# A change to a kernel

A Trainium2 kernel in Tile for eight cores. Each change is traced through the code before it is run; then its result is given, and at the end why.

## The inputs

From the reference program:

~~~python
kernel_name = 'mk_prb_d1_jaxref_r4_92fa31'
~~~

The reference program's inputs, by name, type and shape, before any split over the cores:

~~~text
L0_attn_x: bfloat16 [2, 1024, 512]
L0_attn_Wq: bfloat16 [512, 512]
L0_attn_Wk: bfloat16 [512, 512]
L0_attn_Wv: bfloat16 [512, 512]
L0_attn_Wo: bfloat16 [512, 512]
L0_ffn_router_weight: bfloat16 [8, 512]
L0_ffn_e_score_correction_bias: bfloat16 [8]
L0_ffn_gate_w: bfloat16 [8, 352, 512]
L0_ffn_up_w: bfloat16 [8, 352, 512]
L0_ffn_down_w: bfloat16 [8, 512, 352]
L0_ffn_shared_gate_w: bfloat16 [704, 512]
L0_ffn_shared_up_w: bfloat16 [704, 512]
L0_ffn_shared_down_w: bfloat16 [512, 704]
~~~

## The kernel

This version passes the check below.

~~~python
import concourse.bass as bass
from concourse import masks, mybir
BF = mybir.dt.bfloat16
F32 = mybir.dt.float32
ALU = mybir.AluOpType
ACTF = mybir.ActivationFunctionType
AX = mybir.AxisListType
GROUPS = [list(range(8))]
T = 1024
NT = 8
D = 512
KB = 4
E = 8
IE = 88
IS = 176
FH = E * IE + IS
NF = 7
HD = 32
def input_shard_spec():
    q = ("core_b", "hbm")
    return {
        "L0_attn_x": ("core_a", None, None),
        "L0_attn_Wq": (q, None),
        "L0_attn_Wk": (q, None),
        "L0_attn_Wv": (q, None),
        "L0_attn_Wo": (None, q),
        "L0_ffn_gate_w": (None, q, None),
        "L0_ffn_up_w": (None, q, None),
        "L0_ffn_down_w": (None, None, q),
        "L0_ffn_shared_gate_w": (q, None),
        "L0_ffn_shared_up_w": (q, None),
        "L0_ffn_shared_down_w": (None, q),
    }
def frows(t):
    return min(128, FH - 128 * t)
def kernel(tc, ins, outs):
    nc = tc.nc
    out = outs[0]
    x = ins["L0_attn_x"][0]
    cwD = nc.dram_tensor("cw_bounce", [E, T], BF)
    from contextlib import ExitStack
    with ExitStack() as st:
        cst = st.enter_context(tc.sbuf_pool(name="cst", bufs=1))
        big = st.enter_context(tc.sbuf_pool(name="big", bufs=1))
        wk = st.enter_context(tc.sbuf_pool(name="wk", bufs=3))
        pp = st.enter_context(tc.sbuf_pool(name="pp", bufs=4))
        ps = st.enter_context(tc.psum_pool(name="ps", bufs=1))
        def mm(shape, dt=F32, name="mm"):
            return ps.tile(shape, dt, name=name, tag="mm", bufs=4)
        def sp(shape, name="sp"):
            return ps.tile(shape, F32, name=name, tag="sp", bufs=2)
        xs = big.tile([128, NT, D], BF, name="xs")
        xv = x.rearrange("(t p) f -> p t f", p=128)
        for i in range(4):
            nc.sync.dma_start(out=xs[:, 2 * i:2 * i + 2, :], in_=xv[:, 2 * i:2 * i + 2, :])
        wqkv = big.tile([128, 3, D], BF, name="wqkv")
        for i, n in enumerate(("Wq", "Wk", "Wv")):
            nc.scalar.dma_start(out=wqkv[:, i, :], in_=ins["L0_attn_" + n][:, :])
        rw = cst.tile([E, D], BF, name="rw")
        nc.scalar.dma_start(out=rw[:], in_=ins["L0_ffn_router_weight"][:, :])
        bias_b = cst.tile([128, E], BF, name="bias_b")
        nc.scalar.dma_start(out=bias_b[:], in_=ins["L0_ffn_e_score_correction_bias"][:].partition_broadcast(128))
        def load_rows(name, shname):
            w = big.tile([128, NF, D], BF, name="nat_" + name)
            flat = ins["L0_ffn_" + name][:, :, :].rearrange("e i d -> (e i) d")
            nc.sync.dma_start(out=w[:, 0:5, :], in_=flat[0:640].rearrange("(t p) d -> p t d", p=128))
            nc.sync.dma_start(out=w[0:64, 5, :], in_=flat[640:704])
            sh = ins["L0_ffn_" + shname]
            nc.sync.dma_start(out=w[64:128, 5, :], in_=sh[0:64, :])
            nc.sync.dma_start(out=w[0:112, 6, :], in_=sh[64:176, :])
            return w
        gn = load_rows("gate_w", "shared_gate_w")
        un = load_rows("up_w", "shared_up_w")
        wo = big.tile([128, KB, 128], BF, name="wo")
        nc.sync.dma_start(out=wo[:], in_=ins["L0_attn_Wo"][:, :].rearrange("(b p) f -> p b f", p=128))
        dn = big.tile([128, KB, FH], BF, name="dn")
        dw = ins["L0_ffn_down_w"]
        for b in range(KB):
            nc.sync.dma_start(
                out=dn[:, b, 0:E * IE].rearrange("p (e j) -> p e j", e=E),
                in_=dw[:, 128 * b:128 * b + 128, :].rearrange("e p j -> p e j"))
        nc.sync.dma_start(out=dn[:, :, E * IE:FH],
                          in_=ins["L0_ffn_shared_down_w"][:, :].rearrange("(b p) f -> p b f", p=128))
        ident = cst.tile([128, 128], BF, name="ident")
        masks.make_identity(nc, ident[:])
        mhalf = cst.tile([128, NT], F32, name="mhalf")
        nc.gpsimd.memset(mhalf[:], -0.5)
        gtie = cst.tile([128, NT, 4], F32, name="gtie")
        etie = cst.tile([128, NT, E], F32, name="etie")
        ezer = cst.tile([128, NT, E], F32, name="ezer")
        nc.gpsimd.iota(etie[:], pattern=[[0, NT], [1, E]], base=0, channel_multiplier=0,
                       allow_small_or_imprecise_dtypes=True)
        nc.gpsimd.tensor_scalar(out=gtie[:], in0=etie[:, :, 0:4], scalar1=-2.0 ** -22, scalar2=None, op0=ALU.mult)
        nc.gpsimd.tensor_scalar(out=ezer[:], in0=etie[:], scalar1=-1e-30, scalar2=None, op0=ALU.mult)
        nc.gpsimd.tensor_scalar(out=etie[:], in0=etie[:], scalar1=-2.0 ** -22, scalar2=1.0, op0=ALU.mult, op1=ALU.add)
        ones = cst.tile([128, 32], BF, name="ones")
        nc.vector.memset(ones[:], 1.0)
        neg1 = cst.tile([128, 128], BF, name="neg1")
        nc.vector.memset(neg1[:], -1.0)
        mA = cst.tile([128, 4, 128], BF, name="mA")
        mB = cst.tile([128, 32], BF, name="mB")
        tA = cst.tile([128, 4, 128], BF, name="tA")
        tB = cst.tile([128, 32], BF, name="tB")
        i32 = cst.tile([128, 32], BF, name="i32")
        for tl in (mA, tA):
            nc.gpsimd.memset(tl[:].rearrange("p a b -> p (a b)").bitcast(F32), 0.0)
        nc.gpsimd.memset(mB[:], -30000.0)
        nc.gpsimd.memset(tB[:], -30000.0)
        for g in range(4):
            r = slice(32 * g, 32 * g + 32)
            nc.gpsimd.affine_select(out=mB[r, :], in_=mB[r, :], pattern=[[1, 32]], compare_op=ALU.is_ge,
                                    fill=0.0, base=0, channel_multiplier=-1)
            nc.gpsimd.affine_select(out=tB[r, :], in_=tB[r, :], pattern=[[-1, 32]], compare_op=ALU.is_ge,
                                    fill=0.0, base=0, channel_multiplier=1)
        def build_masks():
            with nc.allow_low_precision("sums of a one and zeros"):
                nc.vector.tensor_reduce(out=i32[:], in_=ident[:].rearrange("p (g c) -> p c g", g=4), axis=AX.X,
                                        op=ALU.add)
            for b in range(4):
                nc.vector.tensor_copy(mA[:, b, 32 * b:32 * b + 31], i32[:, 1:32])
                nc.vector.tensor_copy(tA[:, b, 32 * b + 1:32 * b + 32], i32[:, 0:31])
                if b > 0:
                    nc.vector.tensor_copy(mA[:, b, 0:32 * b], i32[:, 0:1].broadcast_to([128, 32 * b]))
                if b < 3:
                    nc.vector.tensor_copy(tA[:, b, 32 * b + 32:128], i32[:, 31:32].broadcast_to([128, 96 - 32 * b]))
        qT = big.tile([128, T], BF, name="qT")
        kT = big.tile([128, T], BF, name="kT")
        vS = big.tile([128, NT, 128], BF, name="vS")
        mx = big.tile([128, NT, 128], BF, name="mx")
        nc.gpsimd.memset(mx[:].rearrange("p a b -> p (a b)").bitcast(F32), 0.0)
        mT = big.tile([128, T], BF, name="mT")
        order = tc.manual_schedule(engines={mybir.EngineType.PE})
        st.enter_context(order)
        wT = big.tile([128, 3, KB, 128], BF, name="wT")
        woT = big.tile([128, D], BF, name="woT")
        rwT = cst.tile([128, KB, E], BF, name="rwT")
        pt = mm([128, KB, E], BF, "pt")
        for k in range(KB):
            nc.tensor.transpose(pt[:, k, :], rw[:, 128 * k:128 * k + 128], ident[0:E, 0:E])
        nc.scalar.copy(rwT[:], pt[:])
        pt = mm([128, 2, KB, 128], BF, "pt")
        for i in range(2):
            for k in range(KB):
                nc.tensor.transpose(pt[:, i, k, :], wqkv[:, i, 128 * k:128 * k + 128], ident[:])
        nc.scalar.copy(wT[:, 0:2], pt[:])
        pt = mm([128, KB, 128], BF, "pt")
        for k in range(KB):
            nc.tensor.transpose(pt[:, k, :], wqkv[:, 2, 128 * k:128 * k + 128], ident[:])
        nc.scalar.copy(wT[:, 2], pt[:])
        xnT = big.tile([128, KB, T], BF, name="xnT")
        mv = cst.tile([128, NT, 2], F32, name="mv")
        rstd = cst.tile([128, NT], F32, name="rstd")
        lg = sp([128, 2, 512], "lg")[:, 0, 0:NT * E].rearrange("p (t e) -> p t e", e=E)
        def ln_stats(t0):
            for t in (t0, t0 + 1):
                stt = wk.tile([128, 6], F32, name="stt")
                nc.vector.bn_stats(stt[:], xs[:, t, :])
                nc.vector.bn_aggr(mv[:, t, :], stt[:])
            ts = slice(t0, t0 + 2)
            nc.vector.tensor_scalar(out=rstd[:, ts], in0=mv[:, ts, 1], scalar1=1e-5, scalar2=None, op0=ALU.add)
            nc.gpsimd.tensor_tensor(rstd[:, ts], rstd[:, ts], mhalf[:, ts], ALU.pow)
        def ln_tile(t):
            xn = wk.tile([128, D], BF, name="xn")
            nc.vector.tensor_scalar(out=xn[:], in0=xs[:, t, :], scalar1=mv[:, t, 0:1], scalar2=rstd[:, t:t + 1],
                                    op0=ALU.subtract, op1=ALU.mult)
            pt = mm([128, KB, 128], BF, "pt")
            for k in range(KB):
                nc.tensor.transpose(pt[:, k, :], xn[:, 128 * k:128 * k + 128], ident[:])
            nc.scalar.copy(xnT[:, :, 128 * t:128 * t + 128], pt[:])
        def proj_qk(i, n):
            cs = slice(512 * n, 512 * n + 512)
            qp = mm([128, 512], F32, "qp")
            for k in range(KB):
                nc.tensor.matmul(qp[:], lhsT=wT[:, i, k, :], rhs=xnT[:, k, cs], start=(k == 0), stop=(k == KB - 1))
            if i == 0:
                nc.scalar.mul(qT[:, cs], qp[:], HD ** -0.5)
            else:
                nc.vector.tensor_copy(kT[:, cs], qp[:])
        def proj_v(n):
            vp = mm([128, 4, 128], F32, "vp")
            for t in range(4):
                for k in range(KB):
                    nc.tensor.matmul(vp[:, t, :], lhsT=xnT[:, k, 512 * n + 128 * t:512 * n + 128 * t + 128],
                                     rhs=wT[:, 2, k, :], start=(k == 0), stop=(k == KB - 1))
            nc.scalar.copy(vS[:, 4 * n:4 * n + 4, :], vp[:])
        def router(t):
            for k in range(KB):
                nc.tensor.matmul(lg[:, t, :], lhsT=xnT[:, k, 128 * t:128 * t + 128], rhs=rwT[:, k, :],
                                 start=(k == 0), stop=(k == KB - 1))
        for t0 in range(0, NT, 2):
            ln_stats(t0)
            ln_tile(t0)
            ln_tile(t0 + 1)
            if t0 == 4:
                proj_qk(0, 0)
        for t in range(NT):
            router(t)
        proj_qk(1, 0)
        proj_v(0)
        proj_qk(0, 1)
        proj_qk(1, 1)
        proj_v(1)
        build_masks()
        CWB = big.tile([128, NF - 1, T], BF, name="CWB")
        nc.gpsimd.memset(CWB[64:128, 5, :].bitcast(F32), 1.001937866210938)
        R3 = [128, NT, E]
        score = cst.tile(R3, F32, name="score")
        nc.scalar.activation(score[:], lg[:], ACTF.Tanh, scale=0.5)
        nc.vector.tensor_scalar(out=score[:], in0=score[:], scalar1=0.5, scalar2=0.5, op0=ALU.mult, op1=ALU.add)
        sfc = cst.tile(R3, F32, name="sfc")
        nc.vector.tensor_tensor(sfc[:], score[:], bias_b[:].unsqueeze(1).broadcast_to(R3), ALU.add)
        sft = cst.tile(R3, F32, name="sft")
        nc.vector.tensor_tensor(sft[:], sfc[:], etie[:], ALU.mult)
        def top2(v, n, nm):
            sh = [128, NT, n]
            m1 = wk.tile([128, NT], F32, name=nm + "m1")
            nc.vector.tensor_reduce(out=m1[:], in_=v[:], axis=AX.X, op=ALU.max)
            o1 = wk.tile(sh, F32, name=nm + "o1")
            nc.vector.tensor_tensor(o1[:], v[:], m1[:].unsqueeze(2).broadcast_to(sh), ALU.is_equal)
            nc.vector.scalar_tensor_tensor(out=o1[:], in0=o1[:], scalar=-3e38, in1=v[:], op0=ALU.mult, op1=ALU.add)
            m2 = wk.tile([128, NT], F32, name=nm + "m2")
            nc.vector.tensor_reduce(out=m2[:], in_=o1[:], axis=AX.X, op=ALU.max)
            sl = wk.tile(sh, F32, name=nm + "s")
            nc.vector.tensor_tensor(sl[:], v[:], m2[:].unsqueeze(2).broadcast_to(sh), ALU.is_ge)
            return sl
        gsum = cst.tile([128, NT, 4], F32, name="gsum")
        sv = sfc[:].rearrange("p t (g s) -> p t g s", s=2)
        nc.vector.tensor_tensor(gsum[:], sv[:, :, :, 0], sv[:, :, :, 1], ALU.add)
        gab = cst.tile([128, NT, 4], F32, name="gab")
        nc.vector.scalar_tensor_tensor(out=gab[:], in0=gsum[:], scalar=-1.0, in1=gsum[:], op0=ALU.mult, op1=ALU.max)
        nc.vector.tensor_tensor(gab[:], gab[:], gtie[:], ALU.mult)
        nc.vector.tensor_tensor(gsum[:], gsum[:], gab[:], ALU.add)
        gsel = top2(gsum, 4, "g")
        msk = cst.tile(R3, F32, name="msk")
        nc.vector.tensor_tensor(msk[:].rearrange("p t (g s) -> p t g s", s=2),
                                sft[:].rearrange("p t (g s) -> p t g s", s=2),
                                gsel[:].unsqueeze(3).broadcast_to([128, NT, 4, 2]), ALU.mult)
        nc.vector.tensor_tensor(msk[:], msk[:], ezer[:], ALU.add)
        esel = top2(msk, E, "e")
        wsel = cst.tile(R3, F32, name="wsel")
        nc.vector.tensor_tensor(wsel[:], score[:], esel[:], ALU.mult)
        wsum = cst.tile([128, NT], F32, name="wsum")
        nc.vector.tensor_reduce(out=wsum[:], in_=wsel[:], axis=AX.X, op=ALU.add)
        nc.vector.tensor_scalar(out=wsum[:], in0=wsum[:], scalar1=1e-20, scalar2=None, op0=ALU.add)
        wrec = cst.tile([128, NT], F32, name="wrec")
        nc.vector.reciprocal(wrec[:], wsum[:])
        cw = cst.tile([128, E, NT], BF, name="cw")
        nc.vector.scalar_tensor_tensor(out=cw[:].rearrange("p e t -> p t e"), in0=wsel[:], scalar=2.5,
                                       in1=wrec[:].unsqueeze(2).broadcast_to(R3), op0=ALU.mult, op1=ALU.mult)
        def spread_weights():
            pt = mm([64, 128], BF, "ptc")
            nc.tensor.transpose(pt[:], cw[:].rearrange("p e t -> p (e t)"), ident[:])
            cwT = cst.tile([64, 128], BF, name="cwT")
            nc.vector.tensor_copy(cwT[:], pt[:])
            nc.sync.dma_start(out=cwD.rearrange("e (t p) -> (e t) p", p=128), in_=cwT[:])
            for t in range(NF - 1):
                f = 128 * t
                while f < min(128 * t + 128, E * IE):
                    e = f // IE
                    f2 = min((e + 1) * IE, 128 * t + 128)
                    nc.sync.dma_start(out=CWB[f - 128 * t:f2 - 128 * t, t, :],
                                      in_=cwD[e:e + 1, :].broadcast_to([f2 - f, T]))
                    f = f2
        pend = {}
        def row_max(qt, chunks=(0, 1)):
            w = 128 * (qt + 1)
            qs = slice(128 * qt, 128 * qt + 128)
            for ci in chunks:
                c = 512 * ci
                if c >= w:
                    continue
                wc = min(512, w - c)
                diag = c + wc == w
                s = [sp([128, 2, 512], "smax") for _ in range(2)]
                for h in range(4):
                    r = slice(32 * h, 32 * h + 32)
                    nc.tensor.matmul(s[h // 2][:, h % 2, 0:wc], lhsT=qT[r, qs], rhs=kT[r, c:c + wc],
                                     start=True, stop=not diag, tile_position=(32 * h, 0))
                if diag:
                    for b in range(4):
                        for h in range(4):
                            r = slice(32 * h, 32 * h + 32)
                            o = wc - 128 + 32 * b
                            nc.tensor.matmul(s[h // 2][:, h % 2, o:o + 32], lhsT=mA[r, b, :], rhs=mB[r, :],
                                             start=False, stop=b == 3, tile_position=(32 * h, 0))
                if w <= 512:
                    dst = [mx[:, qt, 0:64:32], mx[:, qt, 64:128:32]]
                else:
                    m = wk.tile([128, 4], F32, name="mpart", bufs=4)
                    pend.setdefault(qt, []).append(m)
                    dst = [m[:, 0:2], m[:, 2:4]]
                for a in range(2):
                    nc.vector.tensor_reduce(out=dst[a], in_=s[a][:, :, 0:wc], axis=AX.X, op=ALU.max)
                if len(pend.get(qt, ())) == 2:
                    nc.vector.tensor_tensor(mx[:, qt, 0:128:32], pend[qt][0][:], pend[qt][1][:], ALU.max)
        def max_row(qt):
            pt = mm([128, 128], BF, "ptm")
            nc.tensor.transpose(pt[:], mx[:, qt, :], ident[:])
            nc.vector.tensor_copy(mT[:, 128 * qt:128 * qt + 128], pt[:])
        gT = big.tile([128, KB, FH], BF, name="gT")
        uT = big.tile([128, KB, FH], BF, name="uT")
        dT = big.tile([128, NF + 1, D], BF, name="dT")
        hT = big.tile([128, NF, T], BF, name="hT")
        ev = [0]
        def evac(o, i):
            ev[0] += 1
            if ev[0] % 2:
                nc.vector.tensor_copy(o, i)
            else:
                nc.scalar.copy(o, i)
        def wtrans(dst, src, k):
            pt = mm([128, FH], BF, "ptw")
            for t in range(NF):
                r = frows(t)
                nc.tensor.transpose(pt[:, 128 * t:128 * t + r], src[0:r, t, 128 * k:128 * k + 128], ident[0:r, 0:r])
            evac(dst[:, k, :], pt[:])
        def ffn_up(t, n):
            r = frows(t)
            cs = slice(512 * n, 512 * n + 512)
            g = mm([128, 512], F32, "g")
            for k in range(KB):
                nc.tensor.matmul(g[0:r, :], lhsT=gT[:, k, 128 * t:128 * t + r], rhs=xnT[:, k, cs],
                                 start=(k == 0), stop=(k == KB - 1))
            u = mm([128, 512], F32, "u")
            for k in range(KB):
                nc.tensor.matmul(u[0:r, :], lhsT=uT[:, k, 128 * t:128 * t + r], rhs=xnT[:, k, cs],
                                 start=(k == 0), stop=(k == KB - 1))
            a = wk.tile([128, 512], BF, name="sil", bufs=4)
            nc.scalar.activation(a[0:r, :], g[0:r, :], ACTF.Silu)
            nc.vector.tensor_tensor(hT[0:r, t, cs], a[0:r, :], u[0:r, :], ALU.mult)
            if t < NF - 1:
                nc.gpsimd.tensor_tensor(hT[:, t, cs], hT[:, t, cs], CWB[:, t, cs], ALU.mult)
        def wo_trans():
            pt = mm([128, KB, 128], BF, "pto")
            for b in range(KB):
                nc.tensor.transpose(pt[:, b, :], wo[:, b, :], ident[:])
            evac(woT[:], pt[:].rearrange("p b f -> p (b f)"))
        def dn_trans(t):
            n = min(2, NF - t)
            pt = mm([128, 2, KB, 128], BF, "ptd")
            for i in range(n):
                r = frows(t + i)
                for b in range(KB):
                    nc.tensor.transpose(pt[0:r, i, b, :], dn[:, b, 128 * (t + i):128 * (t + i) + r], ident[:])
            r = frows(t + n - 1)
            evac(dT[0:r, t:t + n, :], pt[0:r, 0:n].rearrange("p i b f -> p i (b f)"))
        for k in range(KB):
            wtrans(gT, gn, k)
            if k == 1:
                spread_weights()
            wtrans(uT, un, k)
            row_max(k)
        for k in range(KB):
            max_row(k)
        mixed = {1: (7, 0), 2: (7, 1), 4: (6, 0), 5: (6, 1), 7: (5, 0), 8: (5, 1), 10: (4, 0), 11: (4, 1)}
        up = [(t, n) for t in range(NF) for n in range(2)]
        for i, (t, n) in enumerate(up):
            ffn_up(t, n)
            if i in mixed:
                qt, c = mixed[i]
                row_max(qt, (c,))
            elif i >= 3 and i % 3 == 0:
                max_row(7 - (i // 3 - 1))
            if i == 3:
                wo_trans()
            if i in (6, 9, 10, 12):
                dn_trans({6: 0, 9: 2, 10: 4, 12: 6}[i])
        ysb = big.tile([128, NT, D], F32, name="ysb")
        pTs, poT, oTs = {}, {}, {}
        def scores_t(blk, jp):
            q0 = 256 * blk
            if jp == 0:
                pTs[blk] = pp.tile([128, blk + 1, 4, 512], BF, name="pT", tag=f"pT{blk}", bufs=1)
            pT = pTs[blk]
            diag = jp == blk
            s = [sp([128, 2, 512], "sT") for _ in range(2)]
            rows = [slice(32 * h, 32 * h + 32) for h in range(4)]
            kj = [slice(256 * jp, 256 * jp + 128), slice(256 * jp + 128, 256 * jp + 256)]
            def o(h, a, b):
                return s[h // 2][:, h % 2, a:b]
            for h in range(4):
                m = mT[32 * h:32 * h + 1, q0:q0 + 256]
                if diag:
                    rhs = m.rearrange("p (a b) -> p a b", a=2).unsqueeze(2).broadcast_to([1, 2, 2, 128])
                    dst = s[h // 2][:, h % 2, :].rearrange("p (a c b) -> p a c b", a=2, c=2)
                else:
                    rhs = m.unsqueeze(1).broadcast_to([1, 2, 256])
                    dst = s[h // 2][:, h % 2, :].rearrange("p (a b) -> p a b", a=2)
                nc.tensor.matmul(dst, lhsT=neg1[32 * h:32 * h + 1, :], rhs=rhs, start=True, stop=False,
                                 tile_position=(32 * h, 0))
            c0 = 128 if diag else 0
            for h in range(4):
                nc.tensor.matmul(o(h, c0, c0 + 256), lhsT=kT[rows[h], kj[0]], rhs=qT[rows[h], q0:q0 + 256],
                                 start=False, stop=False, tile_position=(32 * h, 0))
            for h in range(4):
                nc.tensor.matmul(o(h, c0 + 256, 512), lhsT=kT[rows[h], kj[1]], rhs=qT[rows[h], q0 + c0:q0 + 256],
                                 start=False, stop=not diag, tile_position=(32 * h, 0))
            if diag:
                for off in (128, 384):
                    for b in range(4):
                        for h in range(4):
                            c = off + 32 * b
                            nc.tensor.matmul(o(h, c, c + 32), lhsT=tA[rows[h], b, :], rhs=tB[rows[h], :],
                                             start=False, stop=off == 384 and b == 3, tile_position=(32 * h, 0))
            for a in range(2):
                nc.scalar.activation(pT[:, jp, 2 * a:2 * a + 2, c0:512], s[a][:, :, c0:512], ACTF.Exp)
        def down(tt):
            y = mm([128, D], F32, "y")
            for t in range(NF):
                r = frows(t)
                nc.tensor.matmul(y[:], lhsT=hT[0:r, t, 128 * tt:128 * tt + 128], rhs=dT[0:r, t, :],
                                 start=(t == 0), stop=(t == NF - 1))
            nc.vector.scalar_tensor_tensor(out=ysb[:, tt, :], in0=xs[:, tt, :], scalar=0.25, in1=y[:],
                                           op0=ALU.mult, op1=ALU.add)
        def pv(blk):
            pT = pTs[blk]
            po = mm([128, 512], F32, "po")
            nj = 2 * blk + 2
            for den in range(2):
                for j in range(nj):
                    a = 128 if j == nj - 1 else 0
                    c = 256 * (j % 2) if j < 2 * blk else 128 + 256 * (j % 2)
                    for h in range(4):
                        nc.tensor.matmul(po[32 * h:32 * h + 32, 256 * den + a:256 * den + 256],
                                         lhsT=ones[:] if den else vS[:, j, 32 * h:32 * h + 32],
                                         rhs=pT[:, j // 2, h, c:c + 256 - a],
                                         start=(j == 0), stop=(j == nj - 1), tile_position=(0, 32 * h))
            rc = wk.tile([128, 256], F32, name="rc", bufs=2)
            nc.vector.reciprocal(rc[:], po[:, 256:512])
            oT = wk.tile([128, 256], BF, name="oT", bufs=2)
            nc.vector.tensor_tensor(oT[:], po[:, 0:256], rc[:], ALU.mult)
            oTs[blk] = oT
        def finish(blk):
            ych = wk.tile([128, 2, D], BF, name="ych", bufs=2)
            for half in range(2):
                tt = 2 * blk + half
                y = mm([128, D], F32, "yo")
                nc.tensor.matmul(y[:], lhsT=oTs[blk][:, 128 * half:128 * half + 128], rhs=woT[:], start=True, stop=True)
                nc.vector.tensor_tensor(ych[:, half, :], ysb[:, tt, :], y[:], ALU.add)
            recv = wk.tile([128, 8, 2, 64], BF, name="recv", bufs=2)
            red = wk.tile([128, 2, 2, 64], BF, name="red", bufs=2)
            fin = wk.tile([128, 8, 2, 2, 64], BF, name="fin", bufs=2)
            with tc.collective(replica_groups=GROUPS, shared_outs=[recv[:]], sems=1) as cc:
                inc = cc.remote_dma_broadcast_einops(recv[:], ych[:], remote_sem=cc.sems[0],
                                                     rearrange="R p t (S f) -> S p R t f")
                cc.wait_inc(cc.sems[0], inc, acquire=[recv[:]])
            rv = recv[:].rearrange("p (b r) t f -> p b r t f", b=2)
            t2 = wk.tile([128, 2, 2, 2, 64], F32, name="t2", bufs=2)
            nc.vector.tensor_tensor(t2[:], rv[:, :, 0:2], rv[:, :, 2:4], ALU.add)
            nc.vector.tensor_tensor(red[:], t2[:, :, 0], t2[:, :, 1], ALU.add)
            with tc.collective(replica_groups=GROUPS, shared_outs=[fin[:]], sems=1) as cc:
                inc = cc.remote_dma_broadcast_einops(fin[:], red[:], remote_sem=cc.sems[0],
                                                     repeat="R p b t f -> S p R b t f")
                cc.wait_inc(cc.sems[0], inc, acquire=[fin[:]])
            o2 = wk.tile([128, 2, 2, 8, 64], BF, name="o2", bufs=2)
            nc.vector.tensor_copy(o2[:], fin[:].rearrange("p r b t f -> p b t r f"))
            for b in range(2):
                nc.sync.dma_start(
                    out=out[b, 256 * blk:256 * blk + 256].rearrange("(t p) (r f) -> p t r f", p=128, r=8),
                    in_=o2[:, b])
        rounds = [(b, j) for b in range(3, -1, -1) for j in range(b + 1)]
        ydown = {0: [7], 1: [6], 2: [5], 3: [4], 5: [3], 6: [2], 8: [1], 10: [0]}
        ready = None
        for i in range(len(rounds) + 1):
            if i < len(rounds):
                scores_t(*rounds[i])
            done = rounds[i - 1][0] if i and rounds[i - 1][0] == rounds[i - 1][1] else None
            if done is not None:
                pv(done)
            for tt in ydown.get(i, ()):
                down(tt)
            if ready is not None:
                finish(ready)
            ready = done
        finish(ready)
~~~

## The check

Each version is built for the chip and then run in the instruction-level simulator with its race detector on. The run must end, and the outputs must be finite and agree with the reference within bounds. A version can fail by a data race, a semaphore race, a deadlock, NaN or inf, wrong values, a read of memory that it has not written, or a refusal by the build. The simulator fills memory that was never written with NaN and refuses most reads of bytes that still belong to an earlier tile. Tile gives a tile its slot at its first write; tiles of one tag take their slots in the order in which the code first writes them, while other ready work may be reordered; a deadlock over slots is found when the kernel is built.

## Change 1, to the kernel above

~~~diff
--- before.py
+++ after.py
@@ -85,14 +85,6 @@
         masks.make_identity(nc, ident[:])
         mhalf = cst.tile([128, NT], F32, name="mhalf")
         nc.gpsimd.memset(mhalf[:], -0.5)
-        gtie = cst.tile([128, NT, 4], F32, name="gtie")
-        etie = cst.tile([128, NT, E], F32, name="etie")
-        ezer = cst.tile([128, NT, E], F32, name="ezer")
-        nc.gpsimd.iota(etie[:], pattern=[[0, NT], [1, E]], base=0, channel_multiplier=0,
-                       allow_small_or_imprecise_dtypes=True)
-        nc.gpsimd.tensor_scalar(out=gtie[:], in0=etie[:, :, 0:4], scalar1=-2.0 ** -22, scalar2=None, op0=ALU.mult)
-        nc.gpsimd.tensor_scalar(out=ezer[:], in0=etie[:], scalar1=-1e-30, scalar2=None, op0=ALU.mult)
-        nc.gpsimd.tensor_scalar(out=etie[:], in0=etie[:], scalar1=-2.0 ** -22, scalar2=1.0, op0=ALU.mult, op1=ALU.add)
         ones = cst.tile([128, 32], BF, name="ones")
         nc.vector.memset(ones[:], 1.0)
         neg1 = cst.tile([128, 128], BF, name="neg1")
@@ -102,17 +94,17 @@
         tA = cst.tile([128, 4, 128], BF, name="tA")
         tB = cst.tile([128, 32], BF, name="tB")
         i32 = cst.tile([128, 32], BF, name="i32")
-        for tl in (mA, tA):
-            nc.gpsimd.memset(tl[:].rearrange("p a b -> p (a b)").bitcast(F32), 0.0)
-        nc.gpsimd.memset(mB[:], -30000.0)
-        nc.gpsimd.memset(tB[:], -30000.0)
-        for g in range(4):
-            r = slice(32 * g, 32 * g + 32)
-            nc.gpsimd.affine_select(out=mB[r, :], in_=mB[r, :], pattern=[[1, 32]], compare_op=ALU.is_ge,
-                                    fill=0.0, base=0, channel_multiplier=-1)
-            nc.gpsimd.affine_select(out=tB[r, :], in_=tB[r, :], pattern=[[-1, 32]], compare_op=ALU.is_ge,
-                                    fill=0.0, base=0, channel_multiplier=1)
         def build_masks():
+            for tl in (mA, tA):
+                nc.gpsimd.memset(tl[:].rearrange("p a b -> p (a b)").bitcast(F32), 0.0)
+            nc.gpsimd.memset(mB[:], -30000.0)
+            nc.gpsimd.memset(tB[:], -30000.0)
+            for g in range(4):
+                r = slice(32 * g, 32 * g + 32)
+                nc.gpsimd.affine_select(out=mB[r, :], in_=mB[r, :], pattern=[[1, 32]], compare_op=ALU.is_ge,
+                                        fill=0.0, base=0, channel_multiplier=-1)
+                nc.gpsimd.affine_select(out=tB[r, :], in_=tB[r, :], pattern=[[-1, 32]], compare_op=ALU.is_ge,
+                                        fill=0.0, base=0, channel_multiplier=1)
             with nc.allow_low_precision("sums of a one and zeros"):
                 nc.vector.tensor_reduce(out=i32[:], in_=ident[:].rearrange("p (g c) -> p c g", g=4), axis=AX.X,
                                         op=ALU.add)
@@ -127,13 +119,15 @@
         kT = big.tile([128, T], BF, name="kT")
         vS = big.tile([128, NT, 128], BF, name="vS")
         mx = big.tile([128, NT, 128], BF, name="mx")
-        nc.gpsimd.memset(mx[:].rearrange("p a b -> p (a b)").bitcast(F32), 0.0)
         mT = big.tile([128, T], BF, name="mT")
         order = tc.manual_schedule(engines={mybir.EngineType.PE})
         st.enter_context(order)
         wT = big.tile([128, 3, KB, 128], BF, name="wT")
         woT = big.tile([128, D], BF, name="woT")
         rwT = cst.tile([128, KB, E], BF, name="rwT")
+        pt = mm([128, 128], F32, "warm")
+        for i in range(28):
+            nc.tensor.matmul(pt[:], lhsT=ident[:], rhs=ident[:], start=True, stop=True)
         pt = mm([128, KB, E], BF, "pt")
         for k in range(KB):
             nc.tensor.transpose(pt[:, k, :], rw[:, 128 * k:128 * k + 128], ident[0:E, 0:E])
@@ -195,12 +189,16 @@
                 proj_qk(0, 0)
         for t in range(NT):
             router(t)
-        proj_qk(1, 0)
-        proj_v(0)
-        proj_qk(0, 1)
-        proj_qk(1, 1)
-        proj_v(1)
         build_masks()
+        nc.gpsimd.memset(mx[:].rearrange("p a b -> p (a b)").bitcast(F32), 0.0)
+        gtie = cst.tile([128, NT, 4], F32, name="gtie")
+        etie = cst.tile([128, NT, E], F32, name="etie")
+        ezer = cst.tile([128, NT, E], F32, name="ezer")
+        nc.gpsimd.iota(etie[:], pattern=[[0, NT], [1, E]], base=0, channel_multiplier=0,
+                       allow_small_or_imprecise_dtypes=True)
+        nc.gpsimd.tensor_scalar(out=gtie[:], in0=etie[:, :, 0:4], scalar1=-2.0 ** -22, scalar2=None, op0=ALU.mult)
+        nc.gpsimd.tensor_scalar(out=ezer[:], in0=etie[:], scalar1=-1e-30, scalar2=None, op0=ALU.mult)
+        nc.gpsimd.tensor_scalar(out=etie[:], in0=etie[:], scalar1=-2.0 ** -22, scalar2=1.0, op0=ALU.mult, op1=ALU.add)
         CWB = big.tile([128, NF - 1, T], BF, name="CWB")
         nc.gpsimd.memset(CWB[64:128, 5, :].bitcast(F32), 1.001937866210938)
         R3 = [128, NT, E]
@@ -293,48 +291,41 @@
                     nc.vector.tensor_reduce(out=dst[a], in_=s[a][:, :, 0:wc], axis=AX.X, op=ALU.max)
                 if len(pend.get(qt, ())) == 2:
                     nc.vector.tensor_tensor(mx[:, qt, 0:128:32], pend[qt][0][:], pend[qt][1][:], ALU.max)
-        def max_row(qt):
-            pt = mm([128, 128], BF, "ptm")
-            nc.tensor.transpose(pt[:], mx[:, qt, :], ident[:])
-            nc.vector.tensor_copy(mT[:, 128 * qt:128 * qt + 128], pt[:])
-        gT = big.tile([128, KB, FH], BF, name="gT")
-        uT = big.tile([128, KB, FH], BF, name="uT")
+        def max_rows(q0, q1):
+            pt = mm([128, 2, 128], BF, "ptm")
+            for i, qt in enumerate((q0, q1)):
+                nc.tensor.transpose(pt[:, i, :], mx[:, qt, :], ident[:])
+            nc.vector.tensor_copy(mT[:, 128 * q0:128 * q1 + 128], pt[:].rearrange("p a b -> p (a b)"))
+        guT = big.tile([128, NF, 2, KB, 128], BF, name="guT")
         dT = big.tile([128, NF + 1, D], BF, name="dT")
         hT = big.tile([128, NF, T], BF, name="hT")
-        ev = [0]
-        def evac(o, i):
-            ev[0] += 1
-            if ev[0] % 2:
-                nc.vector.tensor_copy(o, i)
-            else:
-                nc.scalar.copy(o, i)
-        def wtrans(dst, src, k):
-            pt = mm([128, FH], BF, "ptw")
-            for t in range(NF):
-                r = frows(t)
-                nc.tensor.transpose(pt[:, 128 * t:128 * t + r], src[0:r, t, 128 * k:128 * k + 128], ident[0:r, 0:r])
-            evac(dst[:, k, :], pt[:])
+        def wtrans(t):
+            r = frows(t)
+            pt = mm([128, 2, KB, 128], BF, "ptw")
+            for i, w in enumerate((gn, un)):
+                for k in range(KB):
+                    nc.tensor.transpose(pt[:, i, k, 0:r], w[0:r, t, 128 * k:128 * k + 128], ident[0:r, 0:r])
+            nc.scalar.copy(guT[:, t, :, :, 0:r], pt[:, :, :, 0:r])
         def ffn_up(t, n):
             r = frows(t)
             cs = slice(512 * n, 512 * n + 512)
-            g = mm([128, 512], F32, "g")
-            for k in range(KB):
-                nc.tensor.matmul(g[0:r, :], lhsT=gT[:, k, 128 * t:128 * t + r], rhs=xnT[:, k, cs],
-                                 start=(k == 0), stop=(k == KB - 1))
-            u = mm([128, 512], F32, "u")
-            for k in range(KB):
-                nc.tensor.matmul(u[0:r, :], lhsT=uT[:, k, 128 * t:128 * t + r], rhs=xnT[:, k, cs],
-                                 start=(k == 0), stop=(k == KB - 1))
+            gu = []
+            for i in range(2):
+                g = mm([128, 512], F32, "gu")
+                for k in range(KB):
+                    nc.tensor.matmul(g[0:r, :], lhsT=guT[:, t, i, k, 0:r], rhs=xnT[:, k, cs],
+                                     start=(k == 0), stop=(k == KB - 1))
+                gu.append(g)
             a = wk.tile([128, 512], BF, name="sil", bufs=4)
-            nc.scalar.activation(a[0:r, :], g[0:r, :], ACTF.Silu)
-            nc.vector.tensor_tensor(hT[0:r, t, cs], a[0:r, :], u[0:r, :], ALU.mult)
+            nc.scalar.activation(a[0:r, :], gu[0][0:r, :], ACTF.Silu)
+            nc.vector.tensor_tensor(hT[0:r, t, cs], a[0:r, :], gu[1][0:r, :], ALU.mult)
             if t < NF - 1:
                 nc.gpsimd.tensor_tensor(hT[:, t, cs], hT[:, t, cs], CWB[:, t, cs], ALU.mult)
         def wo_trans():
             pt = mm([128, KB, 128], BF, "pto")
             for b in range(KB):
                 nc.tensor.transpose(pt[:, b, :], wo[:, b, :], ident[:])
-            evac(woT[:], pt[:].rearrange("p b f -> p (b f)"))
+            nc.scalar.copy(woT[:], pt[:].rearrange("p b f -> p (b f)"))
         def dn_trans(t):
             n = min(2, NF - t)
             pt = mm([128, 2, KB, 128], BF, "ptd")
@@ -343,28 +334,24 @@
                 for b in range(KB):
                     nc.tensor.transpose(pt[0:r, i, b, :], dn[:, b, 128 * (t + i):128 * (t + i) + r], ident[:])
             r = frows(t + n - 1)
-            evac(dT[0:r, t:t + n, :], pt[0:r, 0:n].rearrange("p i b f -> p i (b f)"))
-        for k in range(KB):
-            wtrans(gT, gn, k)
-            if k == 1:
-                spread_weights()
-            wtrans(uT, un, k)
-            row_max(k)
-        for k in range(KB):
-            max_row(k)
-        mixed = {1: (7, 0), 2: (7, 1), 4: (6, 0), 5: (6, 1), 7: (5, 0), 8: (5, 1), 10: (4, 0), 11: (4, 1)}
+            nc.scalar.copy(dT[0:r, t:t + n, :], pt[0:r, 0:n].rearrange("p i b f -> p i (b f)"))
+        wtrans(0)
+        proj_qk(1, 0)
+        proj_qk(0, 1)
+        proj_qk(1, 1)
+        chunks = [(7, 0), (7, 1), (6, 0), (6, 1), (5, 0), (5, 1), (4, 0), (4, 1), (3, 0), (2, 0), (1, 0), (0, 0)]
+        extra = {0: lambda: proj_v(0), 2: lambda: proj_v(1), 3: spread_weights, 5: lambda: max_rows(6, 7), 6: wo_trans,
+                 7: lambda: dn_trans(0), 8: lambda: dn_trans(2), 9: lambda: max_rows(4, 5), 10: lambda: dn_trans(4),
+                 11: lambda: dn_trans(6), 12: lambda: max_rows(2, 3)}
         up = [(t, n) for t in range(NF) for n in range(2)]
         for i, (t, n) in enumerate(up):
             ffn_up(t, n)
-            if i in mixed:
-                qt, c = mixed[i]
-                row_max(qt, (c,))
-            elif i >= 3 and i % 3 == 0:
-                max_row(7 - (i // 3 - 1))
-            if i == 3:
-                wo_trans()
-            if i in (6, 9, 10, 12):
-                dn_trans({6: 0, 9: 2, 10: 4, 12: 6}[i])
+            if n == 0 and t + 1 < NF:
+                wtrans(t + 1)
+            if i < len(chunks):
+                row_max(chunks[i][0], (chunks[i][1],))
+            if i in extra:
+                extra[i]()
         ysb = big.tile([128, NT, D], F32, name="ysb")
         pTs, poT, oTs = {}, {}, {}
         def scores_t(blk, jp):
@@ -416,7 +403,7 @@
             pT = pTs[blk]
             po = mm([128, 512], F32, "po")
             nj = 2 * blk + 2
-            for den in range(2):
+            for den in (1, 0):
                 for j in range(nj):
                     a = 128 if j == nj - 1 else 0
                     c = 256 * (j % 2) if j < 2 * blk else 128 + 256 * (j % 2)
@@ -426,10 +413,13 @@
                                          rhs=pT[:, j // 2, h, c:c + 256 - a],
                                          start=(j == 0), stop=(j == nj - 1), tile_position=(0, 32 * h))
             rc = wk.tile([128, 256], F32, name="rc", bufs=2)
-            nc.vector.reciprocal(rc[:], po[:, 256:512])
             oT = wk.tile([128, 256], BF, name="oT", bufs=2)
-            nc.vector.tensor_tensor(oT[:], po[:, 0:256], rc[:], ALU.mult)
+            for half in range(2):
+                hs = slice(128 * half, 128 * half + 128)
+                nc.vector.reciprocal(rc[:, hs], po[:, 256 + 128 * half:384 + 128 * half])
+                nc.vector.tensor_tensor(oT[:, hs], po[:, hs], rc[:, hs], ALU.mult)
             oTs[blk] = oT
+        recvs, fins = {}, {}
         def finish(blk):
             ych = wk.tile([128, 2, D], BF, name="ych", bufs=2)
             for half in range(2):
@@ -437,14 +427,15 @@
                 y = mm([128, D], F32, "yo")
                 nc.tensor.matmul(y[:], lhsT=oTs[blk][:, 128 * half:128 * half + 128], rhs=woT[:], start=True, stop=True)
                 nc.vector.tensor_tensor(ych[:, half, :], ysb[:, tt, :], y[:], ALU.add)
-            recv = wk.tile([128, 8, 2, 64], BF, name="recv", bufs=2)
-            red = wk.tile([128, 2, 2, 64], BF, name="red", bufs=2)
-            fin = wk.tile([128, 8, 2, 2, 64], BF, name="fin", bufs=2)
+            recv = recvs[blk] = wk.tile([128, 8, 2, 64], BF, name="recv", bufs=2)
             with tc.collective(replica_groups=GROUPS, shared_outs=[recv[:]], sems=1) as cc:
                 inc = cc.remote_dma_broadcast_einops(recv[:], ych[:], remote_sem=cc.sems[0],
                                                      rearrange="R p t (S f) -> S p R t f")
                 cc.wait_inc(cc.sems[0], inc, acquire=[recv[:]])
-            rv = recv[:].rearrange("p (b r) t f -> p b r t f", b=2)
+        def reduce(blk):
+            red = wk.tile([128, 2, 2, 64], BF, name="red", bufs=2)
+            fin = fins[blk] = wk.tile([128, 8, 2, 2, 64], BF, name="fin", bufs=2)
+            rv = recvs[blk][:].rearrange("p (b r) t f -> p b r t f", b=2)
             t2 = wk.tile([128, 2, 2, 2, 64], F32, name="t2", bufs=2)
             nc.vector.tensor_tensor(t2[:], rv[:, :, 0:2], rv[:, :, 2:4], ALU.add)
             nc.vector.tensor_tensor(red[:], t2[:, :, 0], t2[:, :, 1], ALU.add)
@@ -452,24 +443,30 @@
                 inc = cc.remote_dma_broadcast_einops(fin[:], red[:], remote_sem=cc.sems[0],
                                                      repeat="R p b t f -> S p R b t f")
                 cc.wait_inc(cc.sems[0], inc, acquire=[fin[:]])
+        def store(blk):
             o2 = wk.tile([128, 2, 2, 8, 64], BF, name="o2", bufs=2)
-            nc.vector.tensor_copy(o2[:], fin[:].rearrange("p r b t f -> p b t r f"))
+            nc.vector.tensor_copy(o2[:], fins[blk][:].rearrange("p r b t f -> p b t r f"))
             for b in range(2):
-                nc.sync.dma_start(
+                (nc.sync, nc.scalar)[b].dma_start(
                     out=out[b, 256 * blk:256 * blk + 256].rearrange("(t p) (r f) -> p t r f", p=128, r=8),
                     in_=o2[:, b])
+        st.enter_context(tc.manual_schedule(engines={mybir.EngineType.PE, mybir.EngineType.DVE}))
         rounds = [(b, j) for b in range(3, -1, -1) for j in range(b + 1)]
-        ydown = {0: [7], 1: [6], 2: [5], 3: [4], 5: [3], 6: [2], 8: [1], 10: [0]}
-        ready = None
-        for i in range(len(rounds) + 1):
+        ydown = {0: [7], 1: [6], 2: [5], 3: [4], 5: [3], 6: [2], 8: [1], 9: [0]}
+        todo = []
+        for i in range(len(rounds) + 4):
+            now, todo = todo, []
             if i < len(rounds):
                 scores_t(*rounds[i])
-            done = rounds[i - 1][0] if i and rounds[i - 1][0] == rounds[i - 1][1] else None
-            if done is not None:
-                pv(done)
+            if i == 0:
+                max_rows(0, 1)
+            if 0 < i <= len(rounds) and rounds[i - 1][0] == rounds[i - 1][1]:
+                pv(rounds[i - 1][0])
+                todo.append((finish, rounds[i - 1][0]))
             for tt in ydown.get(i, ()):
                 down(tt)
-            if ready is not None:
-                finish(ready)
-            ready = done
-        finish(ready)
+            for f, blk in now:
+                f(blk)
+                nxt = {finish: reduce, reduce: store}.get(f)
+                if nxt:
+                    todo.append((nxt, blk))
~~~

### Trace

1. The hunks, in order.
 - Constants: `gtie`, `etie`, `ezer` and the GpSimd fills of `mA`, `mB`, `tA`, `tB` leave their early place. The mask fills go into `build_masks()`.
 - The memset of `mx` leaves its early place. 28 matmuls into a PSUM tile "warm" (tag mm, one bank) are added.
 - After the router, `proj_qk` and `proj_v` are removed. `build_masks()`, the `mx` memset and the tie constants now stand there.
 - `max_row` becomes `max_rows(q0, q1)`. `gT` and `uT` become `guT` [128, 7, 2, 4, 128]. `wtrans` goes by row tile, and `evac` becomes `nc.scalar.copy`.
 - The weight loop is replaced by `wtrans(0)`, three `proj_qk`, and the `up` loop with `chunks` and `extra`. `spread_weights` is `extra[3]`.
 - `pv` runs den 1 before den 0 and divides in halves. `finish` is split into `finish`, `reduce`, `store`. One of two output DMAs goes to the scalar queue.
 - A second `manual_schedule` for PE and DVE is entered, and the last loop becomes a `now`/`todo` list of 14 trips.

2. Masks and constants. Are any read before they are filled at the new place? `mA`, `mB` are first read in `row_max`, whose first call is in the `up` loop, after `build_masks()`. Inside it the memset of `mA` precedes the `tensor_copy` lines. `tA`, `tB` are read in `scores_t`, later still. `etie` is first read by `sft`, and `gtie` and `ezer` after that; all three are filled above `score`. The `mx` memset precedes the first `tensor_reduce` into `mx`. Closed.

3. The warm matmuls. `ident` is bf16 in SBUF, written by `make_identity` above. Output is 128 fp32 columns, 512 bytes of one bank, each with `start=True`. Nothing reads the tile, and the next `pt` of tag mm takes another of four slots. Legal and harmless.

4. Space. `guT` is 7·2·4·128·2 = 14336 B against 2·4·880·2 = 14080 B, so growth is 256 B. The total looks near the limit, so in bytes per partition:
 - big: xs 8192, wqkv 3072, gn and un 14336, wo 1024, dn 7040, qT/kT/vS/mx/mT 10240, wT 3072, woT 1024, xnT 8192, CWB 12288, guT 14336, dT 8192, hT 14336, ysb 16384. Sum 121728.
 - cst: about 6688 after rounding `bias_b` to 32.
 - wk: stt 96, xn 3072, the top2 tiles 2688, mpart 128, sil 4096, rc 2048, oT 1024, ych 4096, recv 4096, red 1024, fin 8192, t2 4096, o2 8192. Sum 42848.
 - pp: 4096·(1+2+3+4) = 40960.
 Total 212224. The Trainium skill's SBUF page gives about 208 KiB usable. It fits by about 600 B on the visible tiles; allocations inside the builder are not printed.

5. PSUM. Tag mm is four one-bank slots; `ptw` is 2·4·128·2 = 2048 B, exactly a bank. Tag sp is two slots of two banks, so all eight are used. The first `row_max(7, (0,))` needs both sp slots, and `lg` holds one. `lg` is freed by the Tanh activation, which depends only on the router matmuls earlier in PE order. No cycle.

6. `wtrans` and the partial tile. For t = 6, r = 112: transposes write `pt[:, i, k, 0:112]`, the copy moves `0:r`, and the matmul reads `guT[:, t, i, k, 0:r]`. Unwritten columns 112 to 127 are never read. `wtrans(t+1)` is called when n = 0, one trip before the next t. `wtrans(0)` precedes the loop. Closed.

7. Row maxima. Chunks go i = 0, 1 for row 7; 2, 3 for row 6; 4, 5 for row 5; 6, 7 for row 4; 8 to 11 for rows 3 to 0. `max_rows(6,7)` at i = 5, `(4,5)` at 9, `(2,3)` at 12 and `(0,1)` in the last loop each come after their rows. `mT[:, 768:1024]` is ready before `scores_t(3, 0)`. Closed.

8. `spread_weights` has moved relative to `ffn_up`; who writes `CWB` before its reads? Previously it ran at k == 1 of the weight loop, ahead of every `ffn_up`. Now the loop body is `ffn_up(t, n)` first and `extra[i]()` last, with `3: spread_weights`.
 - i = 0, `up[0]` = (0, 0): `nc.gpsimd.tensor_tensor(hT[:, t, cs], hT[:, t, cs], CWB[:, t, cs], ALU.mult)` reads `CWB[:, 0, 0:512]`.
 - i = 1 reads `CWB[:, 0, 512:1024]`; i = 2 reads `CWB[:, 1, 0:512]`; i = 3 reads `CWB[:, 1, 512:1024]`, and only then does `spread_weights` issue its DMAs.
 - i = 4 onward, t = 2 and up, reads after the writes.

9. Does any earlier line fill `CWB[:, 0:2, :]`? The only other write is `nc.gpsimd.memset(CWB[64:128, 5, :]...)`, which is t = 5 and partitions 64 to 127. Could dependency tracking put the DMA before the reads? Tile derives dependencies from the order in which instructions are traced: a read traced before a write gets a write-after-read edge. So the broadcast DMAs into tiles 0 and 1 wait for those multiplies. The order is enforced the wrong way round on every schedule.

10. What do the reads return? `CWB` has its slot from the memset, so the access itself is to a placed tile. `big` has bufs=1 and distinct names, so the bytes are not shown to belong to an earlier tile. The simulator fills unwritten memory with NaN. The multiply therefore writes NaN over `hT[:, 0:2, :]`, all 1024 columns. `down` contracts over t = 0 and t = 1 in every `y`, so `ysb` and the outputs become NaN.

11. `pv` order. Den 1's j = 0 matmul clears the bank's bits per quadrant and covers all 256 columns. Den 0's later `start` clears bits after den 1's group is complete, and the data stays, as the skill's PSUM page says that `first_mm` clears bits only. Closed.

12. Last loop. Rounds number 10. `pv` falls at i = 4, 7, 9, 10, `finish` at 5, 8, 10, 11, `reduce` at 6, 9, 11, 12, `store` at 7, 10, 12, 13; `range(14)` reaches them all. `down(0)` at i = 9 precedes `finish(0)` at 11. With two buffers, the third `recv` (i = 10) follows `reduce(3)` at 6, and the third `fin` (11) follows `store(3)` at 7. The fourth `oT` (10) follows `finish(2)` at 8. No slot cycle in PE and DVE order.

13. Weighing. The late `spread_weights` is certain on every schedule: four multiplies use unwritten weights. The thin space margin is only a possibility. No build cycle was found. The failure forecast is NaN, produced by the simulator's fill; a report as an unwritten read is the lesser alternative.

Verdict before the run: it produces NaN or inf (chance of passing: 3 in 100).

### Result

The version read memory that it had not written, or went out of bounds.

~~~text
concourse.bass_interp.WorkerFailure: Worker process crashed during simulation: 1 (exit code 1), 2 (exit code 1), 3 (exit code 1), 4 (exit code 1), 5 (exit code 1), 6 (exit code 1), 7 (exit code 1), 8 (exit code 1)
Worker 1 raised RuntimeError: Attempt to read data for sbuf tensor CWB_390 (id: 53) accessed memory that's uninitialized
(The other workers' errors are in this exception's `raised`, and on stderr.)
~~~

## Trying a fix

Steps 8 to 10 already found this fault: `CWB_390` is the tile `CWB`, read by the GpSimd multiply in `ffn_up` before `extra[3]` traces the DMAs of `spread_weights`. All 8 workers fail, and worker 1's printed error names the read. The call must precede the loop.

~~~diff
--- before.py
+++ after.py
@@ -340,6 +340,7 @@
         proj_qk(0, 1)
         proj_qk(1, 1)
+        spread_weights()
         chunks = [(7, 0), (7, 1), (6, 0), (6, 1), (5, 0), (5, 1), (4, 0), (4, 1), (3, 0), (2, 0), (1, 0), (0, 0)]
-        extra = {0: lambda: proj_v(0), 2: lambda: proj_v(1), 3: spread_weights, 5: lambda: max_rows(6, 7), 6: wo_trans,
+        extra = {0: lambda: proj_v(0), 2: lambda: proj_v(1), 5: lambda: max_rows(6, 7), 6: wo_trans,
                  7: lambda: dn_trans(0), 8: lambda: dn_trans(2), 9: lambda: max_rows(4, 5), 10: lambda: dn_trans(4),
                  11: lambda: dn_trans(6), 12: lambda: max_rows(2, 3)}
~~~

All six row tiles of `CWB` are now written, in traced order, before the first multiply, so each multiply waits for its DMA. The call adds no tile: `ptc` takes one mm slot earlier, and `cw` needs only the router results, so no wait cycle appears. SBUF use is unchanged. The remaining risk is a fault in the row maxima or the split collectives that the crash hid; none was found in the code. Chance of passing: 88 in 100.

The patched version passed the check.

The run confirms the order of writes and reads, not speed or a chip, where the version was not run. The patch cures the fault but over-orders: TensorE's queue holds the up matmuls behind the `ptc` transpose, giving up the place at trip 3. "The call must precede the loop" is false: deferring the first four multiplies also serves. "`cw` needs only the router results" omits `bias_b` and the tie constants.

## Why change 1 failed

Tile orders accesses as traced: a read traced before a write makes that write wait for the read, so no schedule can turn the two round. Before the change the call at `k == 1` of the weight loop protected the multiplies, since that loop stood ahead of `ffn_up`.

A chip would be harmed (not run): the multiplies would use leftover SBUF bytes as weights in `hT`, and `down` sums row tiles 0 and 1 into every output.

The trace in hindsight. The cause was reached, but the form of failure was not: steps 8 and 9 decided it and hold.

Step 10 is false in "The multiply therefore writes NaN over `hT[:, 0:2, :]`": the simulator refused the read. Step 13 is false in "The failure forecast is NaN" and in calling an unwritten read "the lesser alternative": that was the result. The verdict's "it produces NaN or inf" and step 10's NaN outputs fall with them.

Two slips changed nothing. Step 2 is false in "`etie` is first read by `sft`" and in placing the first read of `mB` in `row_max`: the lines that fill `gtie` and `ezer` read `etie` earlier, and `affine_select` reads `mB` earlier, each after its fill. Step 6 miscounts in "one trip before the next t": `wtrans(t + 1)` is called in trip 2t, two trips before the first trip of t + 1.

The space sum of step 4 recounts to 212224 B, about 600 B under the limit. Since the failing version reached simulation, the build had accepted the space and found no slot deadlock, which closes the doubt of step 4 and bears out steps 5 and 12. The patched version keeps the same tiles and passed. No step rested on a left-out line; step 10 guessed the simulator's response.

To carry over. When a producer call moves into a loop beside its consumers, run the first trips by hand and check that each tile region is written in traced order before its first read, because Tile will otherwise make the write wait for the read.
